# A change to a kernel

A Trainium2 kernel in raw Bass. Each change is traced through the code before it is run; then its result is given, and at the end why.

## The inputs

From the reference program:

~~~python
kernel_name = 'mk_macaron_d1_jaxref_r8_8e3625'
~~~

The reference program's inputs, by name, type and shape:

~~~text
L0_attn_hidden_states: float32 [8, 256, 128]
L0_attn_Wq: float32 [128, 128]
L0_attn_Wk: float32 [128, 128]
L0_attn_Wv: float32 [128, 128]
L0_attn_Wg: float32 [128, 128]
L0_attn_Wo: float32 [128, 128]
L0_attn_lepe_w: float32 [128, 1, 5]
L0_attn_lepe_b: float32 [128]
L0_ffn_Wr: float32 [128, 8]
L0_ffn_br: float32 [8]
L0_ffn_W1: float32 [8, 128, 512]
L0_ffn_b1: float32 [8, 512]
L0_ffn_W2: float32 [8, 512, 128]
L0_ffn_b2: float32 [8, 128]
~~~

## The kernel

This version passes the check below. Parts that the changes do not touch are left out, as marked.

~~~python
from contextlib import ExitStack
import numpy as np
import concourse.bass as bass
from concourse import mybir
P = 128
D = 128
TOKENS, SEQ = 2048, 256
HEADS, DK = 8, 16
EXPERTS, HIDDEN = 8, 512
HC = HIDDEN // P
GROUPS = 2
GT = TOKENS // GROUPS // P
GE = GT * EXPERTS
GTILES = (TOKENS // GROUPS - EXPERTS) // P + EXPERTS
NT = GROUPS * GTILES
SLOTS = NT * P
RING = 3
TURN = 6
TURNS = NT // TURN
HALF = 512
TAPS = 5
EPS = 1e-5
WSCALE = 64.0
WCOLS = 4 * HIDDEN
F32, F16, BF16 = mybir.dt.float32, mybir.dt.float16, mybir.dt.bfloat16
I32, U32 = mybir.dt.int32, mybir.dt.uint32
ALU = mybir.AluOpType
ACT = mybir.ActivationFunctionType
X = mybir.AxisListType.X
C_ID, C_MASK, C_COST, C_SINT = 0, 128, 256, 512
C_COSR, C_SINR, C_RANK, C_TILE, C_PART, C_END = 768, 1024, 1280, 1288, 1288 + GTILES, 1291 + GTILES
def constants():
    f = np.zeros((P, C_END), np.float32)
    f[:, C_ID:C_ID + P] = np.eye(P)
    head = np.arange(P) // DK
    f[:, C_MASK:C_MASK + P] = (head[:, None] == head[None, :]) * np.float32(DK ** -0.5)
    inv = (1.0 / np.float32(10000.0) ** (np.arange(0, DK, 2, dtype=np.float32) / np.float32(DK))).astype(np.float32)
    ang = np.arange(SEQ, dtype=np.float32)[:, None] * inv[None, :]
    ang = np.tile(np.concatenate([ang, ang], axis=1), (1, HEADS))
    sign = np.where(np.arange(P) % DK < DK // 2, -1.0, 1.0).astype(np.float32)
    cos, sin = np.cos(ang).astype(np.float32), np.sin(ang).astype(np.float32) * sign[None, :]
    f[:, C_COST:C_COST + SEQ], f[:, C_SINT:C_SINT + SEQ] = cos.T, sin.T
    f[:, C_COSR:C_COSR + SEQ] = cos.reshape(2, P, P).transpose(1, 0, 2).reshape(P, SEQ)
    f[:, C_SINR:C_SINR + SEQ] = sin.reshape(2, P, P).transpose(1, 0, 2).reshape(P, SEQ)
    f[:, C_RANK:C_RANK + EXPERTS] = EXPERTS - np.arange(EXPERTS)
    f[:, C_TILE:C_TILE + GTILES] = np.arange(GTILES)
# ... lines 47 to 55 left out
def program(nc, x_in, wr_in, br_in, w1_in, b1_in, w2_in, b2_in, wattn_in, lepe_in, cf_in, ch_in, out):
    with ExitStack() as ctx:
        def sb(name, shape, dt=F32):
            return ctx.enter_context(nc.sbuf_tensor(name, shape, dt))
        def sem(name):
            return ctx.enter_context(nc.semaphore(name))
        sorted_x = nc.dram_tensor("sorted_x", [SLOTS, 2 * D], F16, kind="Internal").ap()
        sorted_y = nc.dram_tensor("sorted_y", [SLOTS, D], F32, kind="Internal").ap()
        bank = [ctx.enter_context(nc.psum_tensor(f"bank{i}", [P, 512], F32)) for i in range(8)]
        cf, ch = sb("cf", [P, C_END]), sb("ch", [P, 3 * P], F16)
        ident, mask = cf[:, C_ID:C_ID + P], cf[:, C_MASK:C_MASK + P]
        rank = cf[:, C_RANK:C_RANK + EXPERTS]
        ident16, before, ones16 = ch[:, 0:P], ch[:, P:2 * P], ch[:, 2 * P:3 * P]
# ... lines 69 to 78 left out
        std, rstd, shift, eps = sb("std", [P, GT]), sb("rstd", [P, GT]), sb("shift", [P, GT]), sb("eps", [P, 1])
        xn = sb("xn", [P, GT, D])
# ... lines 81 to 89 left out
        cum, first = sb("cum", [P, EXPERTS]), sb("first", [P, EXPERTS])
# ... lines 91 to 109 left out
        rspread, num = sb("rspread", [P, 4 * HEADS, DK]), sb("num", [P, 2, SEQ])
        edge = [sb(f"edge{i}", [P, 2, SEQ]) for i in range(2)]
        local, att = sb("local", [P, 2, 2, SEQ]), sb("att", [P, 2, SEQ])
        gated = sb("gated", [P, HALF])
        x_in_sem = [sem(f"x_loaded{g}") for g in range(GROUPS)]
        consts_loaded, attn_loaded = sem("consts_loaded"), sem("attn_loaded")
        w1_loaded = [sem(f"w1_loaded{h}") for h in range(2)]
        w2_loaded = [sem(f"w2_loaded{h}") for h in range(4)]
        bias_zeroed, bias_loaded = sem("bias_zeroed"), sem("bias_loaded")
        zeros_set, pool_set = sem("zeros_set"), sem("pool_set")
        slots_cleared = [sem(f"slots_cleared{g}") for g in range(GROUPS)]
        w1_high, w2_high, bias_ready = sem("w1_high"), sem("w2_high"), sem("bias_ready")
        w1_scaled = sem("w1_scaled")
        low_pool, low_dve = sem("low_pool"), sem("low_dve")
        stats_ready, std_ready, scale_ready, xn_ready = (
            sem(n) for n in ("stats_ready", "std_ready", "scale_ready", "xn_ready"))
        xn_turned, xnT_ready = sem("xn_turned"), sem("xnT_ready")
        logits_ready, shifted_ready, exp_ready = sem("logits_ready"), sem("shifted_ready"), sem("exp_ready")
        onehot_ready, ranks_ready = sem("onehot_ready"), sem("ranks_ready")
        pos_ready, expert_ready, xs_ready = sem("pos_ready"), sem("expert_ready"), sem("xs_ready")
        isrow_ready = sem("isrow_ready")
        sorted_done = [sem(f"sorted_done{g}") for g in range(GROUPS)]
# ... lines 132 to 134 left out
        y_stored = [sem(f"y_stored{q}") for q in range(2)]
        tile_turned, tileT_ready = sem("tile_turned"), sem("tileT_ready")
        hid_ready, gelu_ready = sem("hid_ready"), sem("gelu_ready")
        acth_ready, actl_ready = sem("acth_ready"), sem("actl_ready")
# ... lines 139 to 149 left out
        x_final, stored = sem("x_final"), sem("stored")
        dve_step, pool_step = sem("dve_step"), sem("pool_step")
        HE = [slice(h * EXPERTS // 2, (h + 1) * EXPERTS // 2) for h in range(2)]
        QE = [slice(h * EXPERTS // 4, (h + 1) * EXPERTS // 4) for h in range(4)]
        NORM = {(0, 0): 0, (0, 1): 1, ("a", 0): 2, ("a", 1): 3, (1, 0): 4, (1, 1): 5}
        ROUTED = {1: 1, 2: 2, 3: 2, 4: 2, 5: 3}
        SPLIT = ROUTED
        def norm_bank(k, h):
            return 6 + h if k == 0 else 5
        def ahead(i, s, d):
            return i + (s + d) // TURN, (s + d) % TURN
        def later(f, i):
            return f > 0 or not isinstance(i, int) or i > 0
        block = ctx.enter_context(nc.Block())
        @block.sync
        def _(sp):
            def load_rows(g):
                sp.dma_start(x[:, g * GT:(g + 1) * GT, :],
                             x_in[g * GT * P:(g + 1) * GT * P, :].rearrange("(t p) d -> p t d", p=P)
                             ).then_inc(x_in_sem[g], 16)
            def clear_slots(g):
                own = slice(g * GTILES * P, (g + 1) * GTILES * P)
                sp.dma_start(sorted_x[own, :].rearrange("(n p) d -> p n d", p=P),
                             zeros[:, None, :].to_broadcast([P, GTILES, 2 * D])).then_inc(slots_cleared[g], 16)
            load_rows(0)
            sp.dma_start(cf[:], cf_in).then_inc(consts_loaded, 16)
            sp.dma_start(ch[:], ch_in).then_inc(consts_loaded, 16)
            sp.dma_start(wr[:], wr_in).then_inc(consts_loaded, 16)
            sp.dma_start(br[:], br_in.to_broadcast([P, EXPERTS])).then_inc(consts_loaded, 16)
            for h in range(2):
                sp.dma_start(w1f[:, HE[h], :], w1_in[HE[h]].rearrange("e d h -> d e h")).then_inc(w1_loaded[h], 16)
            sp.wait_ge(zeros_set, 1)
            clear_slots(0)
            for h in range(4):
                sp.dma_start(w2f[:, QE[h], :].rearrange("p e (c d) -> p e c d", c=HC),
                             w2_in[QE[h]].rearrange("e (c p) d -> p e c d", p=P)).then_inc(w2_loaded[h], 16)
            load_rows(1)
            clear_slots(1)
            sp.dma_start(wattn[:], wattn_in).then_inc(attn_loaded, 16)
            sp.dma_start(lepe[:], lepe_in).then_inc(attn_loaded, 16)
            def load_tile_rows(f, i, q):
                if later(f, i):
                    sp.wait_ge(tile_turned, f * NT + i * TURN + (q * RING + RING - TURN))
                row = i * (TURN * P) + q * RING * P
                sp.dma_start(ringX[:, q * RING:(q + 1) * RING, :],
                             sorted_x[bass.ds(row, RING * P), :].rearrange("(t p) d -> p t d", p=P)).then_inc(x_landed[q], 16)
            def load_weights(f, i, s):
                tile = i * TURN + s
                e = sp.value_load(expert[0:1, bass.ds(tile, 1)], min_val=0, max_val=EXPERTS - 1)
                if later(f, i):
                    sp.wait_ge(y_ready, f * NT + i * TURN + (s + 1 - TURN))
                sp.dma_start(ringW[:, s, :], table[:, bass.ds(e, 1), :]).then_inc(w_landed[s], 16)
            def turn(f, i):
                for s in range(TURN):
                    if s % RING == 0:
                        load_tile_rows(f, i, s // RING)
                    load_weights(f, i, s)
            def first_turn(f):
                sp.wait_ge(expert_ready, GROUPS * f + 1)
                for s in range(RING):
                    load_weights(f, 0, s)
                sp.wait_ge(sorted_done[0], 16 * GT * (f + 1))
                for q in range(2):
                    load_tile_rows(f, 0, q)
                for s in range(RING, TURN):
                    load_weights(f, 0, s)
            def middle_turn(f, i):
                load_tile_rows(f, i, 0)
                for s in range(RING):
                    load_weights(f, i, s)
                sp.wait_ge(expert_ready, GROUPS * f + 2)
                sp.wait_ge(sorted_done[1], 16 * GT * (f + 1))
                load_tile_rows(f, i, 1)
                for s in range(RING, TURN):
                    load_weights(f, i, s)
            sp.wait_ge(low_pool, 1)
            sp.wait_ge(low_dve, 5)
            for f in range(2):
                first_turn(f)
# ... lines 229 to 232 left out
            for g in range(GROUPS):
                for t in range(0, GT, 2):
                    n = g * GT + t
                    sp.wait_ge(x_final, n + 2)
                    sp.dma_start(out[n * P:(n + 2) * P, :].rearrange("(t p) d -> p t d", p=P),
                                 x[:, n:n + 2, :]).then_inc(stored, 16)
            sp.wait_ge(stored, 16 * GROUPS * GT // 2)
        @block.gpsimd
        def _(pool):
# ... lines 242 to 247 left out
            def sort_out(f, g, tiles):
                pool.wait_ge(xs_ready, GROUPS * f + g + 1)
                pool.wait_ge(pos_ready, GROUPS * f + g + 1)
                pool.wait_ge(slots_cleared[g], 16)
# ... lines 252 to 263 left out
            def rotate(a):
                pool.wait_ge(q_used, a + 1)
                nc.gpsimd.tensor_tensor(qr[:, a % 2, :], t1[:], t2[:], ALU.add).then_inc(qr_ready, 1)
                pool.wait_ge(k_used, a + 1)
                nc.gpsimd.tensor_tensor(kr[:], t3[:], t4[:], ALU.add).then_inc(kr_ready, 1)
            def add_edges(a):
                pool.wait_ge(edge_ready, 2 * a + 2)
                pool.wait_ge(gated_ready, a - 1)
                nc.gpsimd.tensor_tensor(local[:, a % 2, :, :], edge[0][:], edge[1][:], ALU.add).then_inc(edge_added, 1)
            every, early, late = range(GT), range(GT // 2), range(GT // 2, GT)
            pool.wait_ge(w1_high, 1)
# ... lines 275 to 290 left out
        def _(sc):
            def deviations(k):
                sc.wait_ge(stats_ready, k + 1)
                nc.scalar.activation(std[:], mv[:, :, 1], ACT.Sqrt, bias=eps[:]).then_inc(std_ready, 1)
            def normalize(k, g):
                sc.wait_ge(scale_ready, k + 1)
                if k:
                    sc.wait_ge(xn_turned, 2 * k)
                    sc.wait_ge(xs_ready, SPLIT[k])
                for t in range(GT):
                    last = nc.scalar.activation(xn[:, t, :], x[:, g * GT + t, :], ACT.Identity, scale=rstd[:, t:t + 1],
                                                bias=shift[:, t:t + 1])
                    if t % 4 == 3:
                        last.then_inc(xn_ready, 1)
            def norm(k, g, h):
                sc.wait_ge(xn_turned, 2 * k + h + 1)
                nc.scalar.copy(xnT[g][:, h * HALF:(h + 1) * HALF], bank[norm_bank(k, h)][:]).then_inc(xnT_ready, 1)
            def probability(f, g):
                sc.wait_ge(shifted_ready, GROUPS * f + g + 1)
                nc.scalar.activation(ex[:], ld[g][:], ACT.Exp).then_inc(exp_ready, 1)
            def turn_copy(f, i, s):
                n = f * NT + i * TURN + s
                sc.wait_ge(tile_turned, n + 1)
                if later(f, i) or s >= RING:
                    sc.wait_ge(hid_ready, n + (1 - RING))
                nc.scalar.copy(ringT[:, s % RING, :], bank[6 + s % 2][:, 0:P].bitcast(F16)).then_inc(tileT_ready, 1)
            def gelu(f, i, s):
                n = f * NT + i * TURN + s
                sc.wait_ge(hid_ready, n + 1)
                if later(f, i) or s >= RING:
                    sc.wait_ge(actl_ready, n + (1 - RING))
                nc.scalar.activation(act[:, s % RING, :], bank[s % RING][:], ACT.Gelu, scale=1.0 / WSCALE).then_inc(gelu_ready, 1)
            def y_copy(f, i, s):
                q = s // RING
                sc.wait_ge(y_ready, f * NT + i * TURN + s + 1)
                if s % RING == 0 and later(f, i):
                    sc.wait_ge(y_stored[q], f * (16 * TURNS) + i * 16)
                nc.scalar.activation(ybuf[:, s, :], bank[3 + s % 2][:, 0:D], ACT.Copy, scale=1.0 / WSCALE).then_inc(y_copied, 1)
                if s % RING == RING - 1:
                    sc.wait_ge(y_copied, f * NT + i * TURN + s + 1)
                    row = i * (TURN * P) + q * RING * P
                    sc.dma_start(sorted_y[bass.ds(row, RING * P), :].rearrange("(t p) d -> p t d", p=P),
                                 ybuf[:, q * RING:(q + 1) * RING, :]).then_inc(y_stored[q], 16)
            def step(f, i, s, first=False, last=False):
                if not last or s + 3 < TURN:
                    turn_copy(f, *ahead(i, s, 3))
                if not first or s:
                    y_copy(f, *ahead(i, s, -1))
                if not last or s + 2 < TURN:
                    gelu(f, *ahead(i, s, 2))
                if first and s == 0 and f == 1:
                    for h in range(2):
                        norm(NORM[f, 1], 1, h)
                if last and s == 1 and f == 0:
                    deviations(NORM["a", 0])
                if last and s == 2 and f == 0:
                    normalize(NORM["a", 0], 0)
                if last and s == 3 and f == 0:
                    for h in range(2):
                        norm(NORM["a", 0], 0, h)
                if last and s == 4:
                    probability(f, 1)
            def experts(f):
                for s in range(3):
                    turn_copy(f, 0, s)
                for s in range(2):
                    gelu(f, 0, s)
                for s in range(TURN):
                    step(f, 0, s, first=True)
                with sc.Fori(1, TURNS - 1) as i:
                    for s in range(TURN):
                        step(f, i, s)
                for s in range(TURN):
                    step(f, TURNS - 1, s, last=True)
                y_copy(f, TURNS - 1, TURN - 1)
            def values(a):
                sc.wait_ge(vrow_ready, a + 1)
                nc.scalar.copy(vrow[:, :, 0:P], bank[0][:].rearrange("p (t c) -> p t c", t=4)).then_inc(vrow_copied, 1)
                sc.wait_ge(v_ready, a + 1)
                if a > 1:
                    sc.wait_ge(conv_done, a - 1)
                for b in range(2):
                    last = nc.scalar.activation(vpad[:, a % 2, b, 2:2 + SEQ], bank[4][:, b * SEQ:(b + 1) * SEQ], ACT.Copy,
                                                accum_out=vsum[:, a % 2, b:b + 1])
                last.then_inc(vpad_ready, 1)
                sc.wait_ge(gate_ready, a + 1)
                nc.scalar.copy(gate[:, a % 2, :], bank[1][:]).then_inc(gate_copied, 1)
                sc.wait_ge(vpad_ready, a + 1)
                if a:
                    sc.wait_ge(edge_added, a)
                nc.scalar.activation(edge[0][:], vpad[:, a % 2, :, 0:SEQ], ACT.Identity, scale=lepe[:, 0:1],
                                     bias=lepe[:, TAPS:TAPS + 1]).then_inc(edge_ready, 1)
                nc.scalar.activation(edge[1][:], vpad[:, a % 2, :, TAPS - 1:TAPS - 1 + SEQ], ACT.Copy,
                                     scale=lepe[:, TAPS - 1:TAPS]).then_inc(edge_ready, 1)
            def spread(a):
# ... lines 386 to 399 left out
            sc.wait_ge(pool_set, 1)
            deviations(0)
            normalize(0, 0)
            sc.wait_ge(w1_loaded[0], 16)
            nc.scalar.activation(w1f[:, HE[0], :], w1f[:, HE[0], :], ACT.Copy, scale=WSCALE).then_inc(w1_scaled, 1)
            for h in range(2):
                norm(0, 0, h)
            sc.wait_ge(w1_scaled, 1)
            nc.scalar.copy(table[:, HE[0], 0:HIDDEN], w1f[:, HE[0], :]).then_inc(w1_high, 1)
            sc.wait_ge(w1_loaded[1], 16)
            nc.scalar.activation(table[:, HE[1], 0:HIDDEN], w1f[:, HE[1], :], ACT.Copy, scale=WSCALE).then_inc(w1_high, 1)
            for h in range(4):
                sc.wait_ge(w2_loaded[h], 16)
                nc.scalar.activation(table[:, QE[h], 2 * HIDDEN:3 * HIDDEN], w2f[:, QE[h], :], ACT.Copy,
                                     scale=WSCALE).then_inc(w2_high, 1)
            probability(0, 0)
            deviations(1)
            normalize(1, 1)
            for h in range(2):
                norm(1, 1, h)
            experts(0)
            values(0)
            for a in range(4):
                if a == 2:
                    deviations(NORM[1, 0])
                    normalize(NORM[1, 0], 0)
                    for h in range(2):
                        norm(NORM[1, 0], 0, h)
                spread(a)
                numerators(a)
                if a < 3:
                    values(a + 1)
                if a == 0:
                    deviations(NORM["a", 1])
                    normalize(NORM["a", 1], 1)
                    for h in range(2):
                        norm(NORM["a", 1], 1, h)
            deviations(NORM[1, 1])
            normalize(NORM[1, 1], 1)
            probability(1, 0)
            experts(1)
        @block.vector
        def _(v):
            steps = [0]
            def link(ins):
                steps[0] += 1
                ins.then_inc(dve_step, 1)
                v.wait_ge(dve_step, steps[0])
            def stats(k, g):
                for t in range(GT):
                    last = nc.vector.bn_stats(bn[:, t, :], x[:, g * GT + t, :])
                link(last)
                for t in range(GT):
                    last = nc.vector.bn_aggr(mv[:, t, :], bn[:, t, :])
                last.then_inc(stats_ready, 1)
            def scales(k):
                v.wait_ge(std_ready, k + 1)
                if k:
                    v.wait_ge(xn_ready, 2 * k)
                link(nc.vector.reciprocal(rstd[:], std[:]))
                nc.vector.scalar_tensor_tensor(out=shift[:], in0=mv[:, :, 0], scalar=-1.0, in1=rstd[:],
                                               op0=ALU.mult, op1=ALU.mult).then_inc(scale_ready, 1)
            def split(k, f, g):
                v.wait_ge(xn_ready, 2 * k + 2)
                link(nc.vector.tensor_copy(xs[g][:, :, 0:D], xn[:]))
                nc.vector.tensor_tensor(xs[g][:, :, D:2 * D], xn[:], xs[g][:, :, 0:D], ALU.subtract).then_inc(xs_ready, 1)
            def choose(f, g):
                n = GROUPS * f + g
                v.wait_ge(logits_ready, n + 1)
                all3 = [P, GT, EXPERTS]
                link(nc.vector.tensor_tensor(lg[:], bank[5][:, 0:GE].rearrange("p (t e) -> p t e", t=GT),
                                             br[:, None, :].to_broadcast(all3), ALU.add))
                link(nc.vector.tensor_reduce(top[:], lg[:], X, ALU.max))
                nc.vector.tensor_tensor(ld[g][:], lg[:], top[:, :, None].to_broadcast(all3), ALU.subtract).then_inc(shifted_ready, 1)
                v.wait_ge(shifted_ready, n + 1)
                link(nc.vector.scalar_tensor_tensor(out=score[:], in0=ld[g][:], scalar=0.0, in1=rank[:, None, :].to_broadcast(all3),
                                                    op0=ALU.is_ge, op1=ALU.mult))
                link(nc.vector.tensor_reduce(best[:], score[:], X, ALU.max))
                nc.vector.tensor_tensor(onehot[:], score[:], best[:, :, None].to_broadcast(all3), ALU.is_equal).then_inc(onehot_ready, 1)
            def weigh(f, g):
                v.wait_ge(exp_ready, GROUPS * f + g + 1)
                link(nc.vector.tensor_reduce(exsum[:], ex[:], X, ALU.add))
                link(nc.vector.reciprocal(exsum[:], exsum[:]))
                link(nc.vector.tensor_scalar(coef[g][:], exsum[:], 0.5, None, ALU.mult))
            def place(f, g):
                n = GROUPS * f + g
                all3 = [P, GT, EXPERTS]
                v.wait_ge(ranks_ready, n + 1)
                link(nc.vector.tensor_scalar(cnt[:], bank[5][:, 2 * GE:2 * GE + EXPERTS], float(P - 1), None, ALU.add))
                link(nc.vector.tensor_scalar(tiles[:], cnt[:], P.bit_length() - 1, None, ALU.logical_shift_right))
                link(nc.vector.tensor_tensor_scan(cum[:], ones1[:], tiles[:], 0.0, ALU.mult, ALU.add))
                link(nc.vector.tensor_tensor(first[:], cum[:], tiles[:], ALU.subtract))
                link(nc.vector.tensor_scalar(first[:], first[:], float(P), float(g * GTILES * P), ALU.mult, ALU.add))
                link(nc.vector.tensor_tensor(posw[:], bank[5][:, GE:2 * GE].rearrange("p (t e) -> p t e", t=GT),
                                             first[:, None, :].to_broadcast(all3), ALU.add))
                link(nc.vector.tensor_tensor(posw[:], posw[:], onehot[:], ALU.mult))
                link(nc.vector.tensor_reduce(posf[:], posw[:], X, ALU.add))
                nc.vector.tensor_copy(pos[g][:], posf[:]).then_inc(pos_ready, 1)
                own, tile3 = slice(g * GTILES, (g + 1) * GTILES), [P, GTILES, EXPERTS]
                link(nc.vector.tensor_tensor(over[:], cum[:, None, :].to_broadcast(tile3),
                                             cf[:, C_TILE:C_TILE + GTILES, None].to_broadcast(tile3), ALU.is_le))
                link(nc.vector.tensor_reduce(owner[:], over[:], X, ALU.add))
                nc.vector.tensor_scalar(expert[:, own], owner[:], float(EXPERTS - 1), None, ALU.min).then_inc(expert_ready, 1)
                nc.vector.tensor_scalar(isrow[:, own], owner[:], float(EXPERTS - 1), cf[:, C_PART + 2:C_PART + 3],
                                        ALU.min, ALU.is_equal).then_inc(isrow_ready, 1)
            def biases():
                v.wait_ge(bias_loaded, 16 * 6)
                link(nc.vector.tensor_scalar(bf[:], bf[:], WSCALE, None, ALU.mult))
                link(nc.vector.tensor_copy(bhi[:], bf[:]))
                link(nc.vector.scalar_tensor_tensor(out=bres[:], in0=bhi[:], scalar=cf[:, C_PART:C_PART + 1], in1=bf[:],
                                                    op0=ALU.mult, op1=ALU.add))
                link(nc.vector.tensor_copy(bhi[:], bres[:]))
                nc.vector.scalar_tensor_tensor(out=bias[:], in0=bhi[:], scalar=cf[:, C_PART + 1:C_PART + 2], in1=bres[:],
                                               op0=ALU.mult, op1=ALU.add).then_inc(bias_ready, 1)
            def low_halves(weights, high, high_done, h, own):
                v.wait_ge(high_done, h + 1)
                nc.vector.scalar_tensor_tensor(out=table[:, own, high + HIDDEN:high + 2 * HIDDEN], in0=weights[:, own, :],
                                               scalar=WSCALE, in1=table[:, own, high:high + HIDDEN],
                                               op0=ALU.mult, op1=ALU.subtract).then_inc(low_dve, 1)
            def act_split(f, i, s):
                n, r = f * NT + i * TURN + s, s % RING
                v.wait_ge(gelu_ready, n + 1)
                if later(f, i) or s >= RING:
                    v.wait_ge(y_ready, n + (1 - RING))
                nc.vector.tensor_copy(acth[:, r, :], act[:, r, :]).then_inc(acth_ready, 1)
                v.wait_ge(acth_ready, n + 1)
                nc.vector.tensor_tensor(actl[:, r, :], act[:, r, :], acth[:, r, :], ALU.subtract).then_inc(actl_ready, 1)
            def experts(f):
                for s in range(TURN):
                    act_split(f, 0, s)
                    if s == 1 and f == 1:
                        choose(f, 1)
                    if s == 2 and f == 1:
                        split(NORM[f, 1], f, 1)
                    if s == 3 and f == 1:
                        place(f, 1)
                    if s == TURN - 1:
                        weigh(f, 0)
                with v.Fori(1, TURNS - 1) as i:
                    for s in range(TURN):
                        act_split(f, i, s)
                for s in range(TURN):
                    act_split(f, TURNS - 1, s)
                    if s == 0 or (f == 1 and s == 1):
                        for h in (range(2) if f == 0 else [s]):
                            add_ffn(f, 0, h)
                    if f == 0 and s == 1:
                        stats(NORM["a", 0], 0)
                        scales(NORM["a", 0])
            def add_ffn(f, g, h):
                for t in range(4 * h, 4 * h + 4):
                    v.wait_ge(back_done[g][t], 16 * (f + 1))
                    last = nc.vector.scalar_tensor_tensor(out=x[:, g * GT + t, :], in0=yback[g][:, t, :], scalar=coef[g][:, t:t + 1],
                                                          in1=x[:, g * GT + t, :], op0=ALU.mult, op1=ALU.add)
                    if f == 1:
                        last.then_inc(x_final, 1)
                if f == 0:
                    link(last)
            seq3 = [P, 2, SEQ]
            def two(ap):
                return ap.rearrange("p (b s) -> p b s", b=2)
            def rope(products, banks, tables, used, a, total, done):
                if a:
# ... lines 563 to 566 left out
                if a < 2:
                    v.wait_ge(used, a + 1)
                    nc.vector.tensor_tensor(total, products[0][:], products[1][:], ALU.add).then_inc(done, 1)
            def rope_q(a):
                v.wait_ge(q_ready, a + 1)
                rope((t1, t2), (0, 1), (C_COST, C_SINT), q_used, a, qr[:, a % 2, :], qr_ready)
            def rope_k(a):
                v.wait_ge(k_ready, a + 1)
                rope((t3, t4), (2, 3), (C_COSR, C_SINR), k_used, a, kr[:], kr_ready)
            def conv(a):
                if a < 2:
                    v.wait_ge(edge_ready, 2 * a + 2)
                    nc.vector.tensor_tensor(local[:, a % 2, :, :], edge[0][:], edge[1][:], ALU.add).then_inc(edge_added, 1)
                v.wait_ge(vpad_ready, a + 1)
                v.wait_ge(edge_added, a + 1)
                for k in range(1, TAPS - 1):
                    last = nc.vector.scalar_tensor_tensor(out=local[:, a % 2, :, :], in0=vpad[:, a % 2, :, k:k + SEQ], scalar=lepe[:, k:k + 1],
                                                          in1=local[:, a % 2, :, :], op0=ALU.mult, op1=ALU.add)
                    if k < TAPS - 2:
                        link(last)
                last.then_inc(conv_done, 1)
            def mask_kv(a):
                v.wait_ge(kv_ready, a + 1)
                for b in range(2):
                    kv = bank[6][:, b * (P + 1):(b + 1) * (P + 1)]
                    nc.vector.tensor_tensor(kvm[:, b, :], kv[:, 0:P], mask, ALU.mult)
                    last = nc.vector.tensor_scalar(ksm[:, b, :], mask[:, 0:P:DK], kv[:, P:P + 1], None, ALU.mult)
                last.then_inc(kvm_ready, 1)
            def invert(a):
                v.wait_ge(den_ready, a + 1)
                link(nc.vector.tensor_scalar(den[:].rearrange("p t h -> p (t h)"), bank[6][:, 0:4 * HEADS], float(SEQ), None, ALU.add))
                nc.vector.reciprocal(rden[:], den[:]).then_inc(rden_ready, 1)
            def attend(a):
                v.wait_ge(num_copied, a + 1)
                v.wait_ge(rdenT_ready, a + 1)
                nc.vector.tensor_tensor(att[:], num[:], two(bank[6][:]), ALU.mult).then_inc(att_ready, 1)
                v.wait_ge(att_ready, a + 1)
                v.wait_ge(conv_done, a + 1)
                link(nc.vector.tensor_tensor(att[:], att[:], local[:, a % 2, :, :], ALU.add))
                v.wait_ge(gate_copied, a + 1)
                nc.vector.tensor_tensor(two(gated[:]), att[:], two(gate[:, a % 2, :]), ALU.mult).then_inc(gated_ready, 1)
            def add_attention(a):
                v.wait_ge(proj_ready, a + 1)
                rows = x[:, 4 * a:4 * a + 4, :]
                nc.vector.tensor_tensor(rows, bank[7][:].rearrange("p (t c) -> p t c", t=4), rows, ALU.add).then_inc(x_updated, 1)
            v.wait_ge(consts_loaded, 16 * 4)
            v.wait_ge(pool_set, 1)
            v.wait_ge(x_in_sem[0], 16)
            stats(0, 0)
            scales(0)
            split(0, 0, 0)
            biases()
            choose(0, 0)
            place(0, 0)
            low_halves(w1f, 0, w1_high, 1, HE[1])
            for h in range(4):
                low_halves(w2f, 2 * HIDDEN, w2_high, h, QE[h])
            v.wait_ge(x_in_sem[1], 16)
            stats(1, 1)
            scales(1)
            choose(0, 1)
            split(1, 0, 1)
            place(0, 1)
            experts(0)
            v.wait_ge(attn_loaded, 32)
            rope_q(0)
            rope_k(0)
            mask_kv(0)
            for a in range(4):
                if a == 2:
                    v.wait_ge(x_updated, 2)
                    stats(NORM[1, 0], 0)
                if a < 3:
                    rope_q(a + 1)
                if a == 2:
                    scales(NORM[1, 0])
                invert(a)
                if a < 3:
                    rope_k(a + 1)
                if a == 0:
                    weigh(0, 1)
                    for h in range(2):
                        add_ffn(0, 1, h)
                    stats(NORM["a", 1], 1)
                conv(a)
                if a == 0:
                    scales(NORM["a", 1])
                if a == 2:
                    choose(1, 0)
                    split(NORM[1, 0], 1, 0)
                    place(1, 0)
                attend(a)
                if a < 3:
                    mask_kv(a + 1)
                add_attention(a)
            v.wait_ge(x_updated, 4)
            stats(NORM[1, 1], 1)
            scales(NORM[1, 1])
            experts(1)
            weigh(1, 1)
            for h in range(2):
                add_ffn(1, 1, h)
        @block.tensor
        def _(pe):
            def norm(k, g, h):
                pe.wait_ge(xn_ready, 2 * k + h + 1)
                if k:
                    pe.wait_ge(xnT_ready, 2 * k + h)
                    if h == 0:
                        pe.wait_ge(pos_ready, ROUTED[k])
                for t in range(4):
                    last = nc.tensor.transpose(bank[norm_bank(k, h)][:, t * P:(t + 1) * P], xn[:, 4 * h + t, :], ident)
                last.then_inc(xn_turned, 1)
            def logits(k, f, g):
                pe.wait_ge(xnT_ready, 2 * k + 2)
                for t in range(GT):
                    last = nc.tensor.matmul(bank[5][:, t * EXPERTS:(t + 1) * EXPERTS], xnT[g][:, t * P:(t + 1) * P], wr[:],
                                            start=True, stop=True)
                last.then_inc(logits_ready, 1)
            def ranks(f, g):
                pe.wait_ge(onehot_ready, GROUPS * f + g + 1)
                hot = onehot[:].rearrange("p t e -> p (t e)")
                nc.tensor.matmul(bank[5][:, GE:2 * GE], before, hot, start=True, stop=False, skip_group_check=True)
                for d in range(1, GT):
                    nc.tensor.matmul(bank[5][:, GE + d * EXPERTS:2 * GE], ones16, hot[:, 0:GE - d * EXPERTS], start=False, stop=False,
                                     skip_group_check=True)
                for t in range(GT):
                    last = nc.tensor.matmul(bank[5][:, 2 * GE:2 * GE + EXPERTS], ones16, onehot[:, t, :], start=False,
                                            stop=(t == GT - 1), skip_group_check=True)
                last.then_inc(ranks_ready, 1)
            def turn(f, i, s):
                n = f * NT + i * TURN + s
                if s % RING == 0:
                    pe.wait_ge(x_landed[s // RING], f * (16 * TURNS) + i * 16 + 16)
                if later(f, i) or s > 0:
                    pe.wait_ge(tileT_ready, n)
                xt = bank[6 + s % 2][:, 0:P].bitcast(F16)
                for k in range(2):
                    last = nc.tensor.transpose(xt[:, k * P:(k + 1) * P], ringX[:, s, k * D:(k + 1) * D], ident16)
                last.then_inc(tile_turned, 1)
            def hidden(f, i, s):
                n = f * NT + i * TURN + s
                pe.wait_ge(w_landed[s], f * (16 * TURNS) + i * 16 + 16)
                pe.wait_ge(tileT_ready, n + 1)
                if later(f, i) or s >= RING:
                    pe.wait_ge(gelu_ready, n + (1 - RING))
                hb, w, r = bank[s % RING], ringW[:, s, :], s % RING
                xh, xl = ringT[:, r, 0:P], ringT[:, r, P:2 * P]
                for c in range(HC):
                    nc.tensor.matmul(hb[:, c * P:(c + 1) * P], bias[:, c, :], isrow[:, bass.ds(i * TURN + s, 1)].to_broadcast([P, P]),
                                     start=(c == 0), stop=False, skip_group_check=True)
                for c in range(HC):
                    o = hb[:, c * P:(c + 1) * P]
                    hi, lo = w[:, c * P:(c + 1) * P], w[:, HIDDEN + c * P:HIDDEN + (c + 1) * P]
                    nc.tensor.matmul(o, hi, xh, start=False, stop=False, skip_group_check=True)
                    nc.tensor.matmul(o, hi, xl, start=False, stop=False, skip_group_check=True)
                    last = nc.tensor.matmul(o, lo, xh, start=False, stop=(c == HC - 1), skip_group_check=True)
                last.then_inc(hid_ready, 1)
            def project(f, i, s):
                n, r = f * NT + i * TURN + s, s % RING
                pe.wait_ge(actl_ready, n + 1)
                if later(f, i) or s >= 2:
                    pe.wait_ge(y_copied, n - 1)
                o, w = bank[3 + s % 2][:, 0:D], ringW[:, s, 2 * HIDDEN:]
                nc.tensor.matmul(o, isrow[:, bass.ds(i * TURN + s, 1)].to_broadcast([P, P]), bias[:, HC, :], start=True, stop=False)
                for c in range(HC):
                    hi, lo = w[:, c * P:(c + 1) * P], w[:, HIDDEN + c * P:HIDDEN + (c + 1) * P]
                    ah, al = acth[:, r, c * P:(c + 1) * P], actl[:, r, c * P:(c + 1) * P]
                    nc.tensor.matmul(o, ah, hi, start=False, stop=False)
                    nc.tensor.matmul(o, ah, lo, start=False, stop=False)
                    last = nc.tensor.matmul(o, al, hi, start=False, stop=(c == HC - 1))
                last.then_inc(y_ready, 1)
            def step(f, i, s, first=False, last=False):
                if not last or s + 3 < TURN:
                    turn(f, *ahead(i, s, 3))
                if not last or s + 2 < TURN:
                    hidden(f, *ahead(i, s, 2))
                if first and s == 0 and f == 1:
                    for h in range(2):
                        norm(NORM[f, 1], 1, h)
                if first and s == 1 and f == 1:
                    logits(NORM[f, 1], f, 1)
                if first and s == 2 and f == 1:
                    ranks(f, 1)
                if last and f == 0 and s == 3:
                    for h in range(2):
                        norm(NORM["a", 0], 0, h)
                if last and f == 0 and s == 5:
                    queries(0)
                project(f, i, s)
            def experts(f):
                for s in range(3):
                    turn(f, 0, s)
                if f == 0:
                    pe.wait_ge(bias_ready, 1)
                pe.wait_ge(isrow_ready, GROUPS * f + 1)
                for s in range(2):
                    hidden(f, 0, s)
                for s in range(TURN):
                    step(f, 0, s, first=True)
                pe.wait_ge(isrow_ready, GROUPS * f + 2)
                with pe.Fori(1, TURNS - 1) as i:
                    for s in range(TURN):
                        step(f, i, s)
                for s in range(TURN):
                    step(f, TURNS - 1, s, last=True)
            def transposed(a, t=None):
                xt = xnT[a // 2][:, (a % 2) * HALF:(a % 2 + 1) * HALF]
                return xt if t is None else xt[:, t * P:(t + 1) * P]
            def rows_of(b, w, a):
                for t in range(4):
                    last = nc.tensor.matmul(bank[b][:, t * P:(t + 1) * P], transposed(a, t), wattn[:, w, :], start=True, stop=True)
                return last
            def queries(a):
                if a:
                    pe.wait_ge(vrow_copied, a)
                    pe.wait_ge(gate_copied, a)
                else:
                    pe.wait_ge(attn_loaded, 32)
                    pe.wait_ge(gelu_ready, NT)
                pe.wait_ge(xnT_ready, 2 * NORM["a", a // 2] + a % 2 + 1)
                nc.tensor.matmul(bank[0][:], wattn[:, 0, :], transposed(a), start=True, stop=True)
                nc.tensor.matmul(bank[1][:], wattn[:, 1, :], transposed(a), start=True, stop=True).then_inc(q_ready, 1)
            def keys(a):
                if a:
# ... lines 792 to 830 left out
            def output(a):
# ... lines 832 to 835 left out
                last.then_inc(proj_ready, 1)
            pe.wait_ge(consts_loaded, 16 * 4)
            for h in range(2):
                norm(0, 0, h)
# ... lines 840 to 845 left out
            experts(0)
            pe.wait_ge(y_copied, NT - 1)
            keys(0)
            pe.wait_ge(y_copied, NT)
            values_by_rows(0)
            values_gate(0)
# ... lines 852 to 881 left out
def kernel(**inputs):
    import concourse.bacc as bacc
    from concourse.bass_utils import run_bass_kernel_spmd
    def arr(name):
        return np.ascontiguousarray(inputs[name])
    def turned(name):
        return np.asarray(inputs[name]).T
# ... lines 889 to 892 left out
    cf, ch = constants()
# ... lines 894 to 900 left out
    args = [nc.dram_tensor(n, a.shape, mybir.dt.from_np(a.dtype), kind="ExternalInput").ap() for n, a in arrays.items()]
    out = nc.dram_tensor("out", [TOKENS, D], F32, kind="ExternalOutput").ap()
# ... lines 903 to 906 left out
~~~

## The check

Each version is built for the chip and then run in the instruction-level simulator with its race detector on. The run must end, and the outputs must be finite and agree with the reference within bounds. A version can fail by a data race, a semaphore race, a deadlock, NaN or inf, wrong values, a read of memory that it has not written, or a refusal by the build. The simulator fills memory that was never written with NaN and refuses most reads of bytes that still belong to an earlier tile. The race detector takes semaphore waits and drains, with what follows from them, as order. Queue order serves between TensorE's matmuls and transposes, except in the row-tile case below; on another engine it does not order a compute instruction's write after an earlier compute instruction's read, whatever the distance. It also counts as data races, when nothing orders them, two engines on one PSUM bank and 32-partition quadrant, reads included; two matmuls from different row tiles of one tiling mode into one bank and quadrant; and two Pool instructions in which different Q7 cores both read or both write the same 16 partitions, the cores being counted from each operand's start partition. A wait on an engine's compute instruction covers its earlier compute instructions. Most reads of SBUF or PSUM bytes last written under another tensor's name are refused, padding included.

## Change 1, to the kernel above

~~~diff
--- before.py
+++ after.py
@@ -27,8 +27,11 @@
 ALU = mybir.AluOpType
 ACT = mybir.ActivationFunctionType
 X = mybir.AxisListType.X
-C_ID, C_MASK, C_COST, C_SINT = 0, 128, 256, 512
-C_COSR, C_SINR, C_RANK, C_TILE, C_PART, C_END = 768, 1024, 1280, 1288, 1288 + GTILES, 1291 + GTILES
+C_ID, C_MASK, C_RANK = 0, P, 2 * P
+C_TILE = C_RANK + EXPERTS
+C_PART = C_TILE + GTILES
+C_COST = C_PART + 3
+C_SINT, C_COSR, C_SINR, C_END = C_COST + SEQ, C_COST + 2 * SEQ, C_COST + 3 * SEQ, C_COST + 4 * SEQ
 def constants():
     f = np.zeros((P, C_END), np.float32)
     f[:, C_ID:C_ID + P] = np.eye(P)
@@ -121,8 +124,8 @@
         w1_high, w2_high, bias_ready = sem("w1_high"), sem("w2_high"), sem("bias_ready")
         w1_scaled = sem("w1_scaled")
         low_pool, low_dve = sem("low_pool"), sem("low_dve")
-        stats_ready, std_ready, scale_ready, xn_ready = (
-            sem(n) for n in ("stats_ready", "std_ready", "scale_ready", "xn_ready"))
+        stats_ready, std_ready, scale_ready = sem("stats_ready"), sem("std_ready"), sem("scale_ready")
+        xn_ready = [sem(f"xn_ready{h}") for h in range(2)]
         xn_turned, xnT_ready = sem("xn_turned"), sem("xnT_ready")
         logits_ready, shifted_ready, exp_ready = sem("logits_ready"), sem("shifted_ready"), sem("exp_ready")
         onehot_ready, ranks_ready = sem("onehot_ready"), sem("ranks_ready")
@@ -153,9 +156,8 @@
         QE = [slice(h * EXPERTS // 4, (h + 1) * EXPERTS // 4) for h in range(4)]
         NORM = {(0, 0): 0, (0, 1): 1, ("a", 0): 2, ("a", 1): 3, (1, 0): 4, (1, 1): 5}
         ROUTED = {1: 1, 2: 2, 3: 2, 4: 2, 5: 3}
-        SPLIT = ROUTED
         def norm_bank(k, h):
-            return 6 + h if k == 0 else 5
+            return 6 + h if k == 0 else 5 + h if k == 2 else 5
         def ahead(i, s, d):
             return i + (s + d) // TURN, (s + d) % TURN
         def later(f, i):
@@ -172,10 +174,11 @@
                 sp.dma_start(sorted_x[own, :].rearrange("(n p) d -> p n d", p=P),
                              zeros[:, None, :].to_broadcast([P, GTILES, 2 * D])).then_inc(slots_cleared[g], 16)
             load_rows(0)
-            sp.dma_start(cf[:], cf_in).then_inc(consts_loaded, 16)
+            sp.dma_start(cf[:, 0:C_COST], cf_in[:, 0:C_COST]).then_inc(consts_loaded, 16)
             sp.dma_start(ch[:], ch_in).then_inc(consts_loaded, 16)
             sp.dma_start(wr[:], wr_in).then_inc(consts_loaded, 16)
             sp.dma_start(br[:], br_in.to_broadcast([P, EXPERTS])).then_inc(consts_loaded, 16)
+            load_rows(1)
             for h in range(2):
                 sp.dma_start(w1f[:, HE[h], :], w1_in[HE[h]].rearrange("e d h -> d e h")).then_inc(w1_loaded[h], 16)
             sp.wait_ge(zeros_set, 1)
@@ -183,8 +186,8 @@
             for h in range(4):
                 sp.dma_start(w2f[:, QE[h], :].rearrange("p e (c d) -> p e c d", c=HC),
                              w2_in[QE[h]].rearrange("e (c p) d -> p e c d", p=P)).then_inc(w2_loaded[h], 16)
-            load_rows(1)
             clear_slots(1)
+            sp.dma_start(cf[:, C_COST:], cf_in[:, C_COST:]).then_inc(attn_loaded, 16)
             sp.dma_start(wattn[:], wattn_in).then_inc(attn_loaded, 16)
             sp.dma_start(lepe[:], lepe_in).then_inc(attn_loaded, 16)
             def load_tile_rows(f, i, q):
@@ -296,12 +299,11 @@
                 sc.wait_ge(scale_ready, k + 1)
                 if k:
                     sc.wait_ge(xn_turned, 2 * k)
-                    sc.wait_ge(xs_ready, SPLIT[k])
-                for t in range(GT):
+                    sc.wait_ge(xs_ready, ROUTED[k])
+                for t in range(GT // 2, GT):
                     last = nc.scalar.activation(xn[:, t, :], x[:, g * GT + t, :], ACT.Identity, scale=rstd[:, t:t + 1],
                                                 bias=shift[:, t:t + 1])
-                    if t % 4 == 3:
-                        last.then_inc(xn_ready, 1)
+                last.then_inc(xn_ready[1], 1)
             def norm(k, g, h):
                 sc.wait_ge(xn_turned, 2 * k + h + 1)
                 nc.scalar.copy(xnT[g][:, h * HALF:(h + 1) * HALF], bank[norm_bank(k, h)][:]).then_inc(xnT_ready, 1)
@@ -338,16 +340,17 @@
                     y_copy(f, *ahead(i, s, -1))
                 if not last or s + 2 < TURN:
                     gelu(f, *ahead(i, s, 2))
-                if first and s == 0 and f == 1:
-                    for h in range(2):
-                        norm(NORM[f, 1], 1, h)
+                if first and f == 1 and s == 0:
+                    deviations(NORM[1, 1])
+                    normalize(NORM[1, 1], 1)
+                if first and f == 1 and s in (1, 2):
+                    norm(NORM[1, 1], 1, s - 1)
                 if last and s == 1 and f == 0:
                     deviations(NORM["a", 0])
                 if last and s == 2 and f == 0:
                     normalize(NORM["a", 0], 0)
-                if last and s == 3 and f == 0:
-                    for h in range(2):
-                        norm(NORM["a", 0], 0, h)
+                if last and s in (3, 4) and f == 0:
+                    norm(NORM["a", 0], 0, s - 3)
                 if last and s == 4:
                     probability(f, 1)
             def experts(f):
@@ -375,6 +378,7 @@
                 last.then_inc(vpad_ready, 1)
                 sc.wait_ge(gate_ready, a + 1)
                 nc.scalar.copy(gate[:, a % 2, :], bank[1][:]).then_inc(gate_copied, 1)
+            def edges(a):
                 sc.wait_ge(vpad_ready, a + 1)
                 if a:
                     sc.wait_ge(edge_added, a)
@@ -404,21 +408,22 @@
             nc.scalar.activation(w1f[:, HE[0], :], w1f[:, HE[0], :], ACT.Copy, scale=WSCALE).then_inc(w1_scaled, 1)
             for h in range(2):
                 norm(0, 0, h)
+            deviations(1)
             sc.wait_ge(w1_scaled, 1)
             nc.scalar.copy(table[:, HE[0], 0:HIDDEN], w1f[:, HE[0], :]).then_inc(w1_high, 1)
             sc.wait_ge(w1_loaded[1], 16)
             nc.scalar.activation(table[:, HE[1], 0:HIDDEN], w1f[:, HE[1], :], ACT.Copy, scale=WSCALE).then_inc(w1_high, 1)
+            normalize(1, 1)
             for h in range(4):
                 sc.wait_ge(w2_loaded[h], 16)
                 nc.scalar.activation(table[:, QE[h], 2 * HIDDEN:3 * HIDDEN], w2f[:, QE[h], :], ACT.Copy,
                                      scale=WSCALE).then_inc(w2_high, 1)
+                if h % 2:
+                    norm(1, 1, h // 2)
             probability(0, 0)
-            deviations(1)
-            normalize(1, 1)
-            for h in range(2):
-                norm(1, 1, h)
             experts(0)
             values(0)
+            edges(0)
             for a in range(4):
                 if a == 2:
                     deviations(NORM[1, 0])
@@ -434,8 +439,8 @@
                     normalize(NORM["a", 1], 1)
                     for h in range(2):
                         norm(NORM["a", 1], 1, h)
-            deviations(NORM[1, 1])
-            normalize(NORM[1, 1], 1)
+                if a < 3:
+                    edges(a + 1)
             probability(1, 0)
             experts(1)
         @block.vector
@@ -452,15 +457,23 @@
                 for t in range(GT):
                     last = nc.vector.bn_aggr(mv[:, t, :], bn[:, t, :])
                 last.then_inc(stats_ready, 1)
-            def scales(k):
+            def normalize(k, g):
                 v.wait_ge(std_ready, k + 1)
                 if k:
-                    v.wait_ge(xn_ready, 2 * k)
+                    v.wait_ge(xn_ready[1], k)
                 link(nc.vector.reciprocal(rstd[:], std[:]))
                 nc.vector.scalar_tensor_tensor(out=shift[:], in0=mv[:, :, 0], scalar=-1.0, in1=rstd[:],
                                                op0=ALU.mult, op1=ALU.mult).then_inc(scale_ready, 1)
+                v.wait_ge(scale_ready, k + 1)
+                if k:
+                    v.wait_ge(xn_turned, 2 * k)
+                for t in range(GT // 2):
+                    last = nc.vector.tensor_scalar(xn[:, t, :], x[:, g * GT + t, :], rstd[:, t:t + 1], shift[:, t:t + 1],
+                                                   ALU.mult, ALU.add)
+                last.then_inc(xn_ready[0], 1)
             def split(k, f, g):
-                v.wait_ge(xn_ready, 2 * k + 2)
+                for h in range(2):
+                    v.wait_ge(xn_ready[h], k + 1)
                 link(nc.vector.tensor_copy(xs[g][:, :, 0:D], xn[:]))
                 nc.vector.tensor_tensor(xs[g][:, :, D:2 * D], xn[:], xs[g][:, :, 0:D], ALU.subtract).then_inc(xs_ready, 1)
             def choose(f, g):
@@ -527,11 +540,11 @@
             def experts(f):
                 for s in range(TURN):
                     act_split(f, 0, s)
-                    if s == 1 and f == 1:
-                        choose(f, 1)
                     if s == 2 and f == 1:
                         split(NORM[f, 1], f, 1)
                     if s == 3 and f == 1:
+                        choose(f, 1)
+                    if s == 4 and f == 1:
                         place(f, 1)
                     if s == TURN - 1:
                         weigh(f, 0)
@@ -545,7 +558,8 @@
                             add_ffn(f, 0, h)
                     if f == 0 and s == 1:
                         stats(NORM["a", 0], 0)
-                        scales(NORM["a", 0])
+                    if f == 0 and s == 2:
+                        normalize(NORM["a", 0], 0)
             def add_ffn(f, g, h):
                 for t in range(4 * h, 4 * h + 4):
                     v.wait_ge(back_done[g][t], 16 * (f + 1))
@@ -613,22 +627,23 @@
             v.wait_ge(pool_set, 1)
             v.wait_ge(x_in_sem[0], 16)
             stats(0, 0)
-            scales(0)
+            normalize(0, 0)
+            v.wait_ge(x_in_sem[1], 16)
+            v.wait_ge(xn_ready[1], 1)
+            stats(1, 1)
             split(0, 0, 0)
-            biases()
             choose(0, 0)
             place(0, 0)
+            normalize(1, 1)
             low_halves(w1f, 0, w1_high, 1, HE[1])
+            biases()
             for h in range(4):
                 low_halves(w2f, 2 * HIDDEN, w2_high, h, QE[h])
-            v.wait_ge(x_in_sem[1], 16)
-            stats(1, 1)
-            scales(1)
+            split(1, 0, 1)
             choose(0, 1)
-            split(1, 0, 1)
             place(0, 1)
             experts(0)
-            v.wait_ge(attn_loaded, 32)
+            v.wait_ge(attn_loaded, 48)
             rope_q(0)
             rope_k(0)
             mask_kv(0)
@@ -639,7 +654,7 @@
                 if a < 3:
                     rope_q(a + 1)
                 if a == 2:
-                    scales(NORM[1, 0])
+                    normalize(NORM[1, 0], 0)
                 invert(a)
                 if a < 3:
                     rope_k(a + 1)
@@ -648,9 +663,8 @@
                     for h in range(2):
                         add_ffn(0, 1, h)
                     stats(NORM["a", 1], 1)
+                    normalize(NORM["a", 1], 1)
                 conv(a)
-                if a == 0:
-                    scales(NORM["a", 1])
                 if a == 2:
                     choose(1, 0)
                     split(NORM[1, 0], 1, 0)
@@ -661,7 +675,7 @@
                 add_attention(a)
             v.wait_ge(x_updated, 4)
             stats(NORM[1, 1], 1)
-            scales(NORM[1, 1])
+            normalize(NORM[1, 1], 1)
             experts(1)
             weigh(1, 1)
             for h in range(2):
@@ -669,7 +683,9 @@
         @block.tensor
         def _(pe):
             def norm(k, g, h):
-                pe.wait_ge(xn_ready, 2 * k + h + 1)
+                pe.wait_ge(xn_ready[h], k + 1)
+                if k == 2 and h == 1:
+                    pe.wait_ge(tileT_ready, NT)
                 if k:
                     pe.wait_ge(xnT_ready, 2 * k + h)
                     if h == 0:
@@ -741,16 +757,14 @@
                     turn(f, *ahead(i, s, 3))
                 if not last or s + 2 < TURN:
                     hidden(f, *ahead(i, s, 2))
-                if first and s == 0 and f == 1:
-                    for h in range(2):
-                        norm(NORM[f, 1], 1, h)
-                if first and s == 1 and f == 1:
+                if first and f == 1 and s in (1, 2):
+                    norm(NORM[f, 1], 1, s - 1)
+                if first and s == 3 and f == 1:
                     logits(NORM[f, 1], f, 1)
-                if first and s == 2 and f == 1:
+                if first and s == 4 and f == 1:
                     ranks(f, 1)
-                if last and f == 0 and s == 3:
-                    for h in range(2):
-                        norm(NORM["a", 0], 0, h)
+                if last and f == 0 and s in (3, 4):
+                    norm(NORM["a", 0], 0, s - 3)
                 if last and f == 0 and s == 5:
                     queries(0)
                 project(f, i, s)
@@ -782,7 +796,7 @@
                     pe.wait_ge(vrow_copied, a)
                     pe.wait_ge(gate_copied, a)
                 else:
-                    pe.wait_ge(attn_loaded, 32)
+                    pe.wait_ge(attn_loaded, 48)
                     pe.wait_ge(gelu_ready, NT)
                 pe.wait_ge(xnT_ready, 2 * NORM["a", a // 2] + a % 2 + 1)
                 nc.tensor.matmul(bank[0][:], wattn[:, 0, :], transposed(a), start=True, stop=True)
~~~

### Trace

1. The diff, in order.
 - Constants: `C_*` offsets are renumbered; `cf` is loaded in two DMAs, the second on `attn_loaded`, now awaited at 48.
 - `xn_ready` becomes two semaphores, one per half.
 - `SPLIT` gives way to `ROUTED`. `norm_bank` gives k=2 banks 5 and 6.
 - SP: `load_rows(1)` moves forward.
 - ACT: `normalize` covers t=4..7 only. Norm k=5 moves into `experts(1)`, norm k=2 spreads over s=3,4, `edges` leaves `values`, and the prologue is reordered.
 - DVE: `scales` becomes `normalize`, writing xn t=0..3. `experts`, prologue and attention positions move.
 - PE: `norm` waits on `xn_ready[h]`, with an extra `tileT_ready` wait. Positions in `step` move.

2. Constants. GTILES = 1016//128+8 = 15. RANK=256, TILE=264, PART=279, COST=282, SINT=538, COSR=794, SINR=1050, END=1306. The old END was 1291+15=1306, so the size is unchanged and nothing overlaps. The first DMA covers ident, mask, rank, tile and part; `consts_loaded` still receives four increments of 16. The tables from column 282 are read in `rope`, after DVE's `attn_loaded` 48. Three DMAs give exactly 48, so a partial count cannot meet the wait. ACT reads `lepe` after `vpad_ready`, which follows PE work behind PE's wait of 48.

3. `xn_ready` counts. [0] is raised only by DVE and [1] only by ACT, once per k. PE half h transposes `xn[:, 4*h+t, :]`, so h=0 matches DVE's rows and h=1 ACT's. `split` waits for both at k+1. No wait can be met by two producers.

4. DVE `normalize`, new operands: fp32 `tensor_scalar` with two [P,1] fp32 pointer scalars. The Trainium skill's page on VectorE requires two such scalars to share a dtype, which holds. rstd is linked, and shift is covered by `v.wait_ge(scale_ready, k + 1)`.
 Could the next reciprocal overwrite rstd while a reader runs? ACT's reads are covered by `xn_ready[1] >= k`. DVE's own earlier reads are covered by later links, since each next norm first runs `stats`, whose `link(last)` wait covers earlier DVE instructions.
 xn overwrite: PE is covered by `xn_turned >= 2k` on both engines. DVE's split reads are covered by later links, and for ACT by `xs_ready >= ROUTED[k]` (1,2,2,2,3 for k=1..5, splits being made for k=0,1,4,5).

5. `stats(1,1)` now precedes `split(0,0,0)`. It rewrites mv: ACT's `deviations(0)` read it before `std_ready` 1, already awaited; DVE's shift read is covered by the `scale_ready` wait. `deviations(1)` rewrites std after ACT passed `scale_ready` 1, which follows the reciprocal. Closed.

6. Prologue progress. ACT: norm 0, `deviations(1)` (stats_ready 2, needing x group 1, now loaded early), w1_high 1 and 2, `normalize(1,1)`. DVE reaches `normalize(1,1)` after `place(0,0)`, which needs PE logits and ranks of group 0; ACT's `norm(0,0,h)` has already run. DVE's `low_halves` for w1 needs w1_high 2, issued before ACT's `normalize`. The w2 halves need ACT past `normalize(1,1)`, whose scale_ready 2 is already raised. ACT's `norm(1,1,0)` needs xn_turned 3: PE wants xn_ready[0]>=2, xnT_ready>=2, pos_ready>=1, all raised earlier. Half 1 wants xnT_ready 3, just given. PE lines 840-845 are left out, but pos_ready 1 implies ranks(0,0) came earlier. `biases` still precedes PE's `bias_ready` wait.

7. Norm k=2 in the last turn. DVE: act_split(1), `stats`, act_split(2), `normalize`. std_ready 3 comes from ACT s=1, after y_copy(0) and gelu(3): these need project(0) and hidden(3), neither needing DVE beyond act_split(0). ACT s=2 issues y_copy(1) and gelu(4), then its half. PE s=3 issues hidden(5), norm half 0, project(3); xn_ready[0] 3 does not depend on PE s=3. ACT s=3 does gelu(5), then copies half 0, xnT_ready 5. PE s=4 half 1 follows. No cycle.

8. Bank 6 for k=2, h=1. Could ACT still read a turned tile there? `pe.wait_ge(tileT_ready, NT)` = 30 is after every turn copy of f=0, and PE's last turn was at s=2. ACT copies bank 6 at s=4. A later PE writer of bank 6 stands behind `pe.wait_ge(y_copied, NT - 1)`: 29 is y_copy of tile 28, at ACT s=5, after that copy. queries(0) uses banks 0 and 1. Bank 5 is protected by pos_ready 2.

9. Norm k=5 in `experts(1)`. Could DVE, stuck in `normalize(5)` before act_split(0), block ACT before `deviations(5)`? ACT does turn copies 0..3 and gelu 0..2 first. gelu(2) has n=32 and needs actl_ready 30, already reached in f=0, and hid_ready 33, which PE issues before project(0). So ACT reaches `deviations(5)` and DVE continues.
 - PE s=1: half 0 needs xn_ready[0] 6, xnT_ready 10, pos_ready 3. ACT s=1 copies it, giving 11. PE and ACT s=2 do half 1.
 - PE s=3: logits needs xnT_ready 12. DVE chooses at s=3 after act_split(3), so project(2) and hidden(5) are not held.
 - PE s=4: ranks needs onehot_ready 4. DVE's act_split(4) precedes `place`, so project(4) is free. w_landed for tile 36 needs y_ready 31, given by project(0). isrow_ready 4 is awaited after the first turn, after `place` is possible.
 Both halves share bank 5, the second behind xnT_ready 11.

10. Attention, a=0. `normalize("a",1)` now precedes `conv(0)`. Could ACT need conv(0) before `deviations(3)`? ACT must pass spread(0), numerators(0) and values(1); the wait on `edge_added` is now in `edges(1)`, after norm 3. In values(1) the `conv_done` wait needs a>1. Bodies of spread and numerators are left out; invert(0) precedes the new wait, and the printed waits show no conv dependence. Nor could PE's vrow_ready 2 need attend(0), since the earlier DVE `scales` also stood before attend(0) and behind values(1).
 DVE's conv(1) needs edge_ready 4 from edges(1), which follows ACT norm 3; rope_q(2) already needs xnT_ready 7, so no new cycle arises. edges(2) and edges(3) directly follow values(2) and values(3), as in the earlier order.

11. Buffers around `edges`. vpad reuse in values(2): conv_done 1 implies edge_added 1, which implies edge_ready 2, so edges(0) has read it. edge[] reuse is guarded by `edge_added >= a`. The gate rewrite for a=2 follows spread(1), past invert(1), issued after attend(0).

12. x accesses. add_ffn(0,1) is linked before stats(3) and normalize(3). Later add_attention writes come after PE outputs that depend on the norm. The DVE halves round twice where ACT uses one fused step, a difference of fp32 rounding size.

13. Forecast: no fault is found. The riskiest new access is PE's transpose of k=2's second half into bank 6, closed by `pe.wait_ge(tileT_ready, NT)`. The remaining risk is a left-out wait in the attention helpers that would block values(1) on conv(0). The version is expected to pass.

Verdict before the run: it passes the check (chance of passing: 85 in 100).

### Result

The version passed the check.

## Why change 1 passed

A near version deadlocked:

~~~text
DeadlockException: Deadlock detected!
simulate(): machine quiescent with 11 timeline(s) still parked — deadlock:
  Core 0: DVE waits for ACT, ACT waits for PL, PL waits for DVE.
  The program has branches, so an instruction said to be still to come may never run.
  Core 0: DVE is stuck at I-2320 (EventSemaphore, just before kernel.py:460): std_ready (Sem123) is 3 and must be >= 4. ACT I-1611 (Activation, kernel.py:297) would add 1, but comes 3 instructions after I-1608, where ACT is stuck; 2 more instructions would add to it.
[cut]
~~~

From that version to this one:

~~~diff
--- before.py
+++ after.py
@@ -379,4 +379,5 @@
                 sc.wait_ge(gate_ready, a + 1)
                 nc.scalar.copy(gate[:, a % 2, :], bank[1][:]).then_inc(gate_copied, 1)
+            def edges(a):
                 sc.wait_ge(vpad_ready, a + 1)
                 if a:
@@ -423,4 +424,5 @@
             experts(0)
             values(0)
+            edges(0)
             for a in range(4):
                 if a == 2:
@@ -438,4 +440,6 @@
                     for h in range(2):
                         norm(NORM["a", 1], 1, h)
+                if a < 3:
+                    edges(a + 1)
             probability(1, 0)
             experts(1)
~~~

The easiest place to break was attention round 0. DVE's `normalize(NORM["a", 1], 1)` now precedes `conv(0)`, and its `v.wait_ge(std_ready, k + 1)` with k=3 needs 4. ACT supplies that in `deviations(NORM["a", 1])`, which stands after `values(1)`.

In the near version `values(1)` still ended with the edge code, whose `sc.wait_ge(edge_added, a)` needs 1. For a<2 only `conv` on DVE makes that increment, and `conv(0)` stood behind the parked `normalize`: a cycle. The message fits: DVE at I-2320 has `std_ready` 3 and needs 4; ACT is parked at I-1608, three instructions before the supplier I-1611. I-1608 is likely the `edge_added` wait. The message's link through PL is likely Pool's `add_edges`, also an adder to `edge_added`. The wait that holds Pool on DVE is not shown: the message is cut, Pool's calls are left out, and the first wait in `add_edges` is on `edge_ready`, which ACT raises.

Here `def edges(a):` splits the code off, and `edges(a + 1)` follows norm 3. ACT therefore raises `std_ready` to 4 before it waits for `edge_added` 1. In the kernel before the change the wait sat in `values`, but `conv(0)` preceded `scales(NORM["a", 1])`.

The deciding rule, from the code and the message: each engine's waits run in its queue order, so a supplier must not stand behind a wait that is met only by work its consumer issues after the wait for that supplier.

On a chip. No chip run of this version is shown, and a pass in the simulator leaves that open.

The trace in hindsight. The forecast was right. Step 10 decided it: it asked whether ACT needs `conv(0)` before `deviations(3)` and closed this with the `edge_added` wait standing in `edges(1)`, after norm 3. The near run confirms that this was the live risk. The recounts agree: `cf` ends at 1306, `attn_loaded` reaches 48, `gelu(2)` at n=32 needs `actl_ready` 30, and `queries(2)` needs `xnT_ready` 7. Steps 6, 10 and 11 leaned partly on left-out lines: PE's prologue, `spread`, `numerators`, and the order of `spread(1)` after `invert(1)`. The pass settles the doubt left in steps 10 and 13, that hidden attention waits might tie `values(1)` to `conv(0)`.

To carry over. When work that waits on another engine is moved ahead of a step on its own queue, trace the supplier's queue backwards and check that no earlier wait there needs the step that was overtaken.
